# A change to a kernel

A Trainium2 kernel in Tile for eight cores. Each change is traced through the code before it is run; then its result is given, and at the end why.

## The inputs

From the reference program:

~~~python
kernel_name = 'mk_prb_d1_jaxref_r8_732617'
~~~

The reference program's inputs, by name, type and shape, before any split over the cores:

~~~text
L0_attn_x: bfloat16 [4, 1024, 256]
L0_attn_w_qkv: bfloat16 [6144, 256]
L0_attn_w_out: bfloat16 [256, 2048]
L0_ffn_up_kernel: bfloat16 [256, 1024]
L0_ffn_up_bias: bfloat16 [1024]
L0_ffn_down_kernel: bfloat16 [1024, 256]
L0_ffn_down_bias: bfloat16 [256]
~~~

## The kernel

This version passes the check below.

~~~python
import math
import numpy as np
import concourse.bass as bass
import concourse.tile as tile
from concourse import mybir
BF = mybir.dt.bfloat16
F16 = mybir.dt.float16
F32 = mybir.dt.float32
I32 = mybir.dt.int32
U16 = mybir.dt.uint16
ACT = mybir.ActivationFunctionType
ALU = mybir.AluOpType
AX = mybir.AxisListType
S = 1024
D = 256
HD = 128
NH = 8
SCALE = 1.0 / math.sqrt(HD)
SHIFT = 16.0
ORDER = [(h, q) for h in range(5) for q in range(2)] + [(h, q) for q in range(2) for h in range(5, 8)]
def input_shard_spec():
    b = ("core_a", "core_b")
    return {
        "L0_attn_x": (b, None, None),
        "L0_attn_w_out": (None, "hbm"),
        "L0_ffn_up_kernel": (None, "hbm"),
        "L0_ffn_up_bias": ("hbm",),
        "L0_ffn_down_kernel": ("hbm", None),
    }
def _tables():
    import ml_dtypes
    inv = 1.0 / 10000.0 ** (np.arange(0, HD, 2, dtype=np.float64) / HD)
    pos = np.arange(S).reshape(128, 8).T.reshape(-1)
    f = np.outer(inv, pos.astype(np.float64))
    cos = np.concatenate([np.cos(f), np.cos(f)], 0)
    sin = np.concatenate([np.sin(f), -np.sin(f)], 0)
    return [np.eye(128).astype(ml_dtypes.bfloat16)] + [a.astype(np.float16) for a in (np.eye(128), cos, sin)]
def kernel(tc, ins, outs):
    nc = tc.nc
    out = outs[0]
    x, wqkv, wout = ins["L0_attn_x"], ins["L0_attn_w_qkv"], ins["L0_attn_w_out"]
    upk, upb = ins["L0_ffn_up_kernel"], ins["L0_ffn_up_bias"]
    dnk, dnb = ins["L0_ffn_down_kernel"], ins["L0_ffn_down_bias"]
    eye_d, eyeh_d, cos_d, sin_d = [
        nc.inline_tensor(a, name=n) for a, n in zip(_tables(), ("eye_c", "eyeh_c", "cos_c", "sin_c"))
    ]
    from contextlib import ExitStack
    with ExitStack() as st:
        cst = st.enter_context(tc.sbuf_pool(name="cst", bufs=1))
        shr = st.enter_context(tc.sbuf_pool(name="shr", bufs=1))
        shr2 = st.enter_context(tc.sbuf_pool(name="shr2", bufs=1))
        work = st.enter_context(tc.sbuf_pool(name="work", bufs=2))
        pps = st.enter_context(tc.sbuf_pool(name="pp", bufs=2))
        ps_s = st.enter_context(tc.psum_pool(name="ps_s", bufs=2))
        ps_o = st.enter_context(tc.psum_pool(name="ps_o", bufs=1))
        ps_m = st.enter_context(tc.psum_pool(name="ps_m", bufs=2))
        V, A, P, G = nc.vector, nc.scalar, nc.tensor, nc.gpsimd
        A.preload_act_table_set("natural_log_exp_and_others")
        x_sb = cst.tile([128, 8, D], BF, name="x_sb")
        xr = x[0].rearrange("(p t) d -> p t d", p=128)
        eye = cst.tile([128, 128], BF, name="eye")
        eyeh = cst.tile([128, 128], F16, name="eyeh")
        cos = cst.tile([128, S], F16, name="cos")
        sin = cst.tile([128, S], F16, name="sin")
        nc.sync.dma_start(out=x_sb[:, 0:4], in_=xr[:, 0:4])
        nc.scalar.dma_start(out=eye[:], in_=eye_d[:])
        nc.sync.dma_start(out=x_sb[:, 4:8], in_=xr[:, 4:8])
        nc.scalar.dma_start(out=eyeh[:], in_=eyeh_d[:])
        pid = nc.sync.partition_id()
        half = pid % 2
        w_sb = shr2.tile([128, 24, D], BF, name="w_sb", offset=0)
        def load_w(g, a, b):
            nc.sync.dma_start(
                out=w_sb[:, g * 8 + a : g * 8 + b],
                in_=wqkv[bass.ds(half * 1024 + g * 2048 + a * 128, (b - a) * 128), :].rearrange(
                    "(t p) d -> p t d", p=128
                ),
            )
        load_w(0, 0, 1)
        load_w(1, 0, 1)
        nc.sync.dma_start(out=sin[:], in_=sin_d[:])
        nc.sync.dma_start(out=cos[:], in_=cos_d[:])
        load_w(2, 0, 4)
        load_w(1, 1, 4)
        load_w(0, 1, 4)
        load_w(2, 4, 8)
        load_w(1, 4, 8)
        load_w(0, 4, 8)
        ff = cst.tile([128, 2048], BF, name="ff")
        nc.sync.dma_start(
            out=ff[:, 0:1024].rearrange("p (t n) -> p t n", t=2),
            in_=upk[:, :].rearrange("(t p) n -> p t n", p=128),
        )
        nc.sync.dma_start(
            out=ff[:, 1024:2048].rearrange("p (t n) -> p t n", t=4),
            in_=dnk[:, :].rearrange("(t p) n -> p t n", p=128),
        )
        wo_sb = cst.tile([128, 2, 1024], BF, name="wo_sb")
        nc.sync.dma_start(out=wo_sb[:], in_=wout[:, :].rearrange("(t p) n -> p t n", p=128))
        ub_b = cst.tile([128, 4], BF, name="ub_b")
        with nc.allow_non_contiguous_dma("bias"):
            nc.gpsimd.dma_start(out=ub_b[:], in_=upb[:].rearrange("(t p) -> p t", p=128))
        db_b = cst.tile([128, D], BF, name="db_b")
        nc.gpsimd.dma_start(out=db_b[:], in_=dnb[:].partition_broadcast(128))
        ub = cst.tile([128, 4], F32, name="ub")
        nc.gpsimd.tensor_copy(ub[:], ub_b[:])
        shift = cst.tile([128, 1], F32, name="shift")
        nc.gpsimd.memset(shift[:], -SHIFT)
        eps = cst.tile([128, 1], F32, name="eps")
        nc.gpsimd.memset(eps[:], 1e-5)
        st.enter_context(
            tc.manual_schedule(
                engines={
                    mybir.EngineType.PE,
                    mybir.EngineType.Activation,
                    mybir.EngineType.DVE,
                    mybir.EngineType.Pool,
                }
            )
        )
        st6 = cst.tile([128, 8, 6], F32, name="st6")
        mv = cst.tile([128, 8, 2], F32, name="mv")
        lnv = cst.tile([128, 8], F32, name="lnv")
        rstd = cst.tile([128, 8], F32, name="rstd")
        xn = cst.tile([128, 8, D], F16, name="xn")
        xnT = cst.tile([128, 2, S], F16, name="xnT")
        wT = cst.tile([128, 24, 2, 128], BF, name="wT")
        v_sb = cst.tile([128, 8, NH, 130], F16, name="v_sb")
        G.memset(v_sb[:, :, :, 128:129], 1.0)
        qk = cst.tile([128, 2 * NH, S], F16, name="qk")
        oT = cst.tile([128, NH, S], F16, name="oT")
        rcp = cst.tile([128, NH, 8], F32, name="rcp")
        woT = cst.tile([128, NH, D], BF, name="woT")
        hT = cst.tile([128, 4, S], BF, name="hT")
        yres = cst.tile([128, 8, D], F32, name="yres")
        ysend = cst.tile([128, 8, D], BF, name="ysend")
        fq = cst.tile([128, 2048], BF, name="fq")
        sums = cst.tile([128, 2, 4], F32, name="sums")
        junk = cst.tile([128, D], BF, name="junk")
        def ln_stats():
            for t in range(4):
                V.bn_stats(st6[:, t], x_sb[:, t])
            for t in range(4):
                V.bn_aggr(mv[:, t], st6[:, t])
            for t in range(4):
                A.activation(junk[:], x_sb[:, 4 + t], ACT.Copy, accum_out=sums[:, 0, t : t + 1])
                A.activation(junk[:], x_sb[:, 4 + t], ACT.Square, accum_out=sums[:, 1, t : t + 1])
                if t == 1:
                    ln_rstd(0)
                    ln_apply(0)
            sl = slice(4, 8)
            V.tensor_scalar(mv[:, sl, 0], sums[:, 0], 1.0 / D, None, ALU.mult)
            V.tensor_tensor(lnv[:, sl], mv[:, sl, 0], mv[:, sl, 0], ALU.mult)
            V.scalar_tensor_tensor(
                mv[:, sl, 1], sums[:, 1], 1.0 / D, lnv[:, sl], ALU.mult, ALU.subtract
            )
            ln_rstd(4)
            ln_apply(4)
        def ln_rstd(t0):
            sl = slice(t0, t0 + 4)
            A.activation(lnv[:, sl], mv[:, sl, 1], ACT.Ln, bias=eps[:])
            A.activation(rstd[:, sl], lnv[:, sl], ACT.Exp, scale=-0.5)
        def ln_apply(t0):
            for t in range(t0, t0 + 4):
                V.tensor_scalar(
                    xn[:, t], x_sb[:, t], mv[:, t, 0:1], rstd[:, t : t + 1], ALU.subtract, ALU.mult
                )
        def xn_transpose(t0):
            pt = ps_m.tile([128, 2, 4, 128], F16, name="pt", tag="m")
            for t in range(4):
                for d in range(2):
                    P.transpose(pt[:, d, t], xn[:, t0 + t, d * 128 : (d + 1) * 128], eyeh[:])
            src = pt[:].rearrange("p d t c -> p d (t c)")
            V.tensor_copy(xnT[:, 0, t0 * 128 : t0 * 128 + 512], src[:, 0])
            A.activation(xnT[:, 1, t0 * 128 : t0 * 128 + 512], src[:, 1], ACT.Copy)
        def residual():
            for t in range(8):
                G.tensor_tensor(yres[:, t], x_sb[:, t], db_b[:], ALU.add)
            G.tensor_scalar(yres[:], yres[:], 0.5, None, ALU.mult)
        def w_transpose(tiles, eng):
            pt = ps_m.tile([128, 4, 2, 128], BF, name="pt", tag="m")
            for i, o in enumerate(tiles):
                for d in range(2):
                    P.transpose(pt[:, i, d], w_sb[:, o, d * 128 : (d + 1) * 128], eye[:])
            step = tiles[1] - tiles[0] if len(tiles) > 1 else 1
            if all(tiles[i] == tiles[0] + i * step for i in range(len(tiles))):
                runs = [(0, len(tiles), tiles[0], step)]
            else:
                runs = [(i, 2, tiles[i], tiles[i + 1] - tiles[i]) for i in range(0, len(tiles), 2)]
            for i, n, o, sp in runs:
                dst, src = wT[:, o : o + (n - 1) * sp + 1 : sp], pt[:, i : i + n]
                if eng is A:
                    A.activation(dst, src, ACT.Copy)
                else:
                    V.tensor_copy(dst, src)
        def v_proj(g, t):
            pv = ps_m.tile([128, 512], F32, name="pv", tag="m")
            for d in range(2):
                P.matmul(
                    pv[:],
                    lhsT=xnT[:, d, t * 128 : (t + 1) * 128],
                    rhs=wT[:, 16 + g * 4 : 20 + g * 4, d, :],
                    start=d == 0,
                    stop=d == 1,
                )
            A.activation(
                v_sb[:, t, g * 4 : g * 4 + 4, 0:128],
                pv[:].rearrange("p (h e) -> p h e", h=4),
                ACT.Copy,
            )
        raws = {}
        def qk_proj(o, n):
            if o not in raws:
                raws[o] = work.tile([128, S], F16, name="raw", tag="raw")
            pq = ps_m.tile([128, 512], F32, name="pq", tag="m")
            for d in range(2):
                P.matmul(
                    pq[:],
                    lhsT=wT[:, o, d, :],
                    rhs=xnT[:, d, n * 512 : (n + 1) * 512],
                    start=d == 0,
                    stop=d == 1,
                )
            A.activation(raws[o][:, n * 512 : (n + 1) * 512], pq[:], ACT.Copy)
        def rope(o, sl, eng):
            raw = raws[o]
            w = sl.stop - sl.start
            rot = work.tile([128, S], F16, name="rot", tag="rot")
            cs = work.tile([128, S], F16, name="cs", tag="cs")
            V.tensor_tensor(rot[0:64, :w], raw[64:128, sl], sin[64:128, sl], ALU.mult)
            V.tensor_tensor(rot[64:128, :w], raw[0:64, sl], sin[0:64, sl], ALU.mult)
            eng.tensor_tensor(cs[:, :w], raw[:, sl], cos[:, sl], ALU.mult)
            eng.tensor_tensor(qk[:, o, sl], cs[:, :w], rot[:, :w], ALU.add)
        s_of, p_of, o_of = {}, {}, {}
        def unit(i):
            return ORDER[i // 4] + (i % 4,)
        def scores(i):
            h, qb, p = unit(i)
            if p == 0:
                p_of[h, qb] = pps.tile([128, 8, 512], BF, name="pT", tag="pT")
            s = ps_s.tile([128, 2, 512], F32, name="s", tag="s")
            for j in range(2):
                kt = 2 * p + j
                P.matmul(
                    s[:, j],
                    lhsT=qk[:, NH + h, kt * 128 : (kt + 1) * 128],
                    rhs=qk[:, h, qb * 512 : (qb + 1) * 512],
                    start=True,
                    stop=True,
                )
            A.activation(
                p_of[h, qb][:, 2 * p : 2 * p + 2], s[:], ACT.Exp, bias=shift[:], scale=SCALE
            )
        def values(i):
            h, qb, p = unit(i)
            if p == 0:
                o_of[h, qb] = ps_o.tile([128, 2, 512], F32, name="po", tag="po")
            po, pT = o_of[h, qb], p_of[h, qb]
            for j in range(2):
                kt = 2 * p + j
                for qt in range(4):
                    c = (qt % 2) * 129
                    P.matmul(
                        po[:, qt // 2, c : c + 129],
                        lhsT=pT[:, kt, qt * 128 : (qt + 1) * 128],
                        rhs=v_sb[:, kt, h, 0:129],
                        start=(kt == 0 and qt % 2 == 0),
                        stop=(kt == 7),
                        skip_group_check=True,
                    )
            if p == 3:
                normalize(h, qb)
        on_of = {}
        def normalize(h, qb):
            pov = o_of[h, qb][:, :, 0:258].rearrange("p b (q e) -> p b q e", e=129)
            r = rcp[:, h, qb * 4 : qb * 4 + 4].rearrange("p (b q) -> p b q", b=2)
            V.reciprocal(r, pov[:, :, :, 128])
            on = on_of[h, qb] = work.tile([128, 4, 128], F16, name="on", tag="on")
            V.tensor_tensor(
                on[:].rearrange("p (b q) e -> p b q e", b=2),
                pov[:, :, :, 0:128],
                r.unsqueeze(3).to_broadcast([128, 2, 2, 128]),
                ALU.mult,
            )
        def o_transpose(h, qb):
            pt = ps_m.tile([128, 4, 128], F16, name="pt", tag="m")
            for qt in range(4):
                P.transpose(pt[:, qt], on_of[h, qb][:, qt], eyeh[:])
            dst = oT[:, h, qb * 512 : (qb + 1) * 512]
            src = pt[:].rearrange("p a b -> p (a b)")
            if ORDER.index((h, qb)) < 9:
                A.activation(dst, src, ACT.Copy)
            else:
                V.tensor_copy(dst, src)
        def wo_transpose(g):
            pt = ps_m.tile([128, 4, 2, 128], BF, name="pt", tag="m")
            for i in range(4):
                for n in range(2):
                    h = g * 4 + i
                    P.transpose(pt[:, i, n], wo_sb[:, n, h * 128 : (h + 1) * 128], eye[:])
            V.tensor_copy(woT[:, g * 4 : g * 4 + 4], pt[:].rearrange("p a b c -> p a (b c)"))
        def quantize_ops():
            T = shr.tile([128, 64, 32], BF, name="qT", offset=0)
            X = shr.tile([128, 64, 32], BF, name="qX", offset=4096)
            B = shr.tile([128, 64, 32], BF, name="qA", offset=8192)
            N = shr.tile([128, 64, 32], BF, name="qN", offset=12288)
            L = shr.tile([128, 64, 32], BF, name="qL", offset=16384)
            am = cst.tile([128, 64], F32, name="am")
            sc = cst.tile([128, 64], F32, name="sc")
            rs = cst.tile([128, 64], F32, name="rs")
            u = lambda ap: ap.bitcast(U16)
            ops = []
            for c in range(4):
                b = slice(16 * c, 16 * c + 16)
                f = slice(512 * c, 512 * c + 512)
                t, x_, a, n, l = T[:, b], X[:, b], B[:, b], N[:, b], L[:, b]
                am_, sc_, rs_ = am[:, b], sc[:, b], rs[:, b]
                bc = lambda ap: ap.unsqueeze(2).to_broadcast([128, 16, 32])
                ops += [
                    lambda t=t, f=f: V.transpose(t.rearrange("p a b -> p (a b)"), ff[:, f]),
                    lambda t=t, am_=am_: V.tensor_reduce(
                        am_, t, AX.X, ALU.max, apply_absolute_value=True
                    ),
                    lambda am_=am_: V.tensor_scalar(am_, am_, 1e-30, None, ALU.max),
                    lambda am_=am_, sc_=sc_: V.tensor_scalar(
                        sc_.bitcast(I32), am_.bitcast(I32), 0x7F800000, None, ALU.bitwise_and
                    ),
                    lambda sc_=sc_: V.tensor_scalar(sc_, sc_, 0.25, None, ALU.mult),
                    lambda sc_=sc_, rs_=rs_: V.reciprocal(rs_, sc_),
                    lambda x_=x_, t=t, rs_=rs_: V.tensor_tensor(x_, t, bc(rs_), ALU.mult),
                    lambda x_=x_, a=a: V.tensor_scalar(u(a), u(x_), 0x7FFF, None, ALU.bitwise_and),
                    lambda n=n, a=a: V.tensor_scalar(u(n), u(a), 32.0, None, ALU.add),
                    lambda n=n: V.tensor_scalar(u(n), u(n), 0x7FC0, None, ALU.bitwise_and),
                    lambda n=n: V.tensor_scalar(n, n, 1.0, 6.0, ALU.max, ALU.min),
                    lambda l=l, a=a: V.tensor_scalar(l, a, 0.25, 0.5, ALU.is_ge, ALU.mult),
                    lambda a=a: V.tensor_scalar(a, a, 0.75, 0.5, ALU.is_ge, ALU.mult),
                    lambda l=l, a=a: V.tensor_tensor(l, l, a, ALU.add),
                    lambda n=n, l=l: V.scalar_tensor_tensor(n, n, -1.0, l, ALU.add, ALU.add),
                    lambda x_=x_: V.tensor_scalar(u(x_), u(x_), 0x8000, None, ALU.bitwise_and),
                    lambda n=n, x_=x_: V.tensor_tensor(u(n), u(n), u(x_), ALU.bitwise_or),
                    lambda t=t, n=n, sc_=sc_: V.tensor_tensor(t, n, bc(sc_), ALU.mult),
                    lambda t=t, f=f: V.transpose(fq[:, f], t.rearrange("p a b -> p (a b)")),
                ]
            return ops
        upq = fq[:, 0:1024].rearrange("p (t n) -> p t n", t=2)
        dnq = fq[:, 1024:2048].rearrange("p (t n) -> p t n", t=4)
        def ffn_up(f, n):
            ph = ps_m.tile([128, 512], F32, name="ph", tag="m")
            for d in range(2):
                P.matmul(
                    ph[:],
                    lhsT=upq[:, d, f * 128 : (f + 1) * 128],
                    rhs=xnT[:, d, n * 512 : (n + 1) * 512],
                    start=d == 0,
                    stop=d == 1,
                )
            A.activation(
                hT[:, f, n * 512 : (n + 1) * 512], ph[:], ACT.Gelu_apprx_tanh, bias=ub[:, f : f + 1]
            )
        def project(t, heads, ffn, dst):
            py = ps_m.tile([128, D], F32, name="py", tag="m")
            ts_ = slice(t * 128, (t + 1) * 128)
            mm = [(hT[:, f, ts_], dnq[:, f]) for f in range(4 if ffn else 0)]
            mm += [(oT[:, h, ts_], woT[:, h]) for h in heads]
            for k, (a, b) in enumerate(mm):
                P.matmul(py[:], lhsT=a, rhs=b, start=k == 0, stop=k == len(mm) - 1)
            V.tensor_tensor(dst[:, t], py[:], yres[:, t], ALU.add)
        every = [
            shr2.tile([128, 8, 4 * D], BF, name="every0", offset=0),
            shr.tile([128, 8, 4 * D], BF, name="every1", offset=0),
        ]
        osum = cst.tile([128, 4, 4, D], BF, name="osum")
        groups = [list(range(8))]
        def send(c):
            with tc.collective(replica_groups=groups, shared_outs=[every[c][:]], sems=1) as cc:
                (recv,) = cc.sems
                cc.remote_dma_broadcast_einops(
                    every[c][:],
                    ysend[:, c * 4 : c * 4 + 4].rearrange("p a b -> p (a b)"),
                    remote_sem=recv,
                    repeat="R p f -> S p R f",
                )
                cc.wait_inc(recv, 16, acquire=[every[c][:]])
        def combine(c, b):
            V.tensor_tensor(
                osum[:, b].rearrange("p a b -> p (a b)"),
                every[c][:, 2 * b],
                every[c][:, 2 * b + 1],
                ALU.add,
            )
            nc.sync.dma_start(
                out=out[b].rearrange("(p t) d -> p t d", p=128)[:, c * 4 : c * 4 + 4], in_=osum[:, b]
            )
        w_transpose([0, 8], A)
        ln_stats()
        xn_transpose(0)
        qk_proj(NH, 0)
        rope(NH, slice(0, 512), V)
        qk_proj(0, 0)
        rope(0, slice(0, 512), V)
        w_transpose([16, 17, 18, 19], A)
        xn_transpose(4)
        qk_proj(NH, 1)
        rope(NH, slice(512, 1024), V)
        v_proj(0, 0)
        v_proj(0, 1)
        scores(0)
        w_transpose([1, 9, 2, 10], A)
        qk_proj(0, 1)
        rope(0, slice(512, 1024), V)
        v_proj(0, 2)
        v_proj(0, 3)
        scores(1)
        fill = {i: [] for i in range(64)}
        late = {i: [] for i in range(64)}
        fill[1] += [lambda: v_proj(0, 4), lambda: v_proj(0, 5)]
        fill[2] += [lambda: v_proj(0, 6), lambda: v_proj(0, 7)]
        for h, s0 in ((1, 0), (2, 6), (3, 14), (4, 22), (5, 26), (6, 30), (7, 34)):
            for k, o in enumerate((NH + h, h)):
                for n in range(2):
                    fill[s0 + 2 * k + n] += [lambda o=o, n=n: qk_proj(o, n)]
                late[s0 + 2 * k + 1] += [
                    lambda o=o, e=V if h == 1 else G: rope(o, slice(0, S), e)
                ]
        fill[9] += [lambda: w_transpose([20, 21, 22, 23], A)]
        fill[12] += [lambda: w_transpose([3, 11, 4, 12], A)]
        fill[20] += [lambda: w_transpose([5, 13, 6, 14], A)]
        fill[28] += [lambda: w_transpose([7, 15], A)]
        for t, i in enumerate((10, 11, 12, 13, 18, 19, 20, 21)):
            fill[i] += [lambda t=t: v_proj(1, t)]
        for u in range(15):
            h, qb = ORDER[u]
            fill[4 * u + 5] += [lambda h=h, qb=qb: o_transpose(h, qb)]
        late[38] += [residual]
        fill[38] += [lambda: wo_transpose(0)]
        fill[39] += [lambda: wo_transpose(1)]
        qops = quantize_ops()
        i = 4
        while qops:
            for _ in range(3 if i % 4 == 0 else 2):
                if qops:
                    late[i] += [qops.pop(0)]
            i += 1
        for t in range(4, 8):
            fill[43 + t] += [lambda t=t: project(t, [], True, yres)]
        for t in range(4):
            fill[54 + t] += [lambda t=t: project(t, range(NH), True, ysend)]
        fill[58] += [lambda: send(0)]
        for t in range(4, 8):
            fill[55 + t] += [lambda t=t: project(t, range(4, 7 if t >= 7 else 6), False, yres)]
        W = 44
        for i in range(64):
            if i == W:
                ffn_up(0, 0)
                values(W)
                project(4, range(4), False, yres)
                ffn_up(1, 0)
                values(W + 1)
                for k, t in ((2, 5), (3, 6), (4, 7)):
                    ffn_up(k % 4, k // 4)
                    project(t, range(4), False, yres)
                ffn_up(1, 1)
                scores(W + 2)
                ffn_up(2, 1)
                ffn_up(3, 1)
                scores(W + 3)
                for f in fill[W] + fill[W + 1] + late[W] + late[W + 1]:
                    f()
                continue
            if i == W + 1:
                continue
            if i + 2 < 64:
                scores(i + 2)
            for f in fill[i]:
                f()
            values(i)
            for f in late[i]:
                f()
        o_transpose(7, 1)
        for t in range(4, 8):
            project(t, [7] if t >= 7 else [6, 7], False, ysend)
        send(1)
        for c in range(2):
            for b in range(4):
                combine(c, b)
~~~

## The check

Each version is built for the chip and then run in the instruction-level simulator with its race detector on. The run must end, and the outputs must be finite and agree with the reference within bounds. A version can fail by a data race, a semaphore race, a deadlock, NaN or inf, wrong values, a read of memory that it has not written, or a refusal by the build. The simulator fills memory that was never written with NaN and refuses most reads of bytes that still belong to an earlier tile. Tile gives a tile its slot at its first write; tiles of one tag take their slots in the order in which the code first writes them, while other ready work may be reordered; a deadlock over slots is found when the kernel is built.

## Change 1, to the kernel above

~~~diff
--- before.py
+++ after.py
@@ -3,6 +3,7 @@
 import concourse.bass as bass
 import concourse.tile as tile
 from concourse import mybir
+from concourse.replica_groups import get_cc_xor_peer_info
 BF = mybir.dt.bfloat16
 F16 = mybir.dt.float16
 F32 = mybir.dt.float32
@@ -49,6 +50,7 @@
         cst = st.enter_context(tc.sbuf_pool(name="cst", bufs=1))
         shr = st.enter_context(tc.sbuf_pool(name="shr", bufs=1))
         shr2 = st.enter_context(tc.sbuf_pool(name="shr2", bufs=1))
+        shr3 = st.enter_context(tc.sbuf_pool(name="shr3", bufs=1))
         work = st.enter_context(tc.sbuf_pool(name="work", bufs=2))
         pps = st.enter_context(tc.sbuf_pool(name="pp", bufs=2))
         ps_s = st.enter_context(tc.psum_pool(name="ps_s", bufs=2))
@@ -99,11 +101,11 @@
         nc.sync.dma_start(out=wo_sb[:], in_=wout[:, :].rearrange("(t p) n -> p t n", p=128))
         ub_b = cst.tile([128, 4], BF, name="ub_b")
         with nc.allow_non_contiguous_dma("bias"):
-            nc.gpsimd.dma_start(out=ub_b[:], in_=upb[:].rearrange("(t p) -> p t", p=128))
+            nc.sync.dma_start(out=ub_b[:], in_=upb[:].rearrange("(t p) -> p t", p=128))
         db_b = cst.tile([128, D], BF, name="db_b")
-        nc.gpsimd.dma_start(out=db_b[:], in_=dnb[:].partition_broadcast(128))
+        nc.sync.dma_start(out=db_b[:], in_=dnb[:].partition_broadcast(128))
         ub = cst.tile([128, 4], F32, name="ub")
-        nc.gpsimd.tensor_copy(ub[:], ub_b[:])
+        db_h = cst.tile([128, D], F32, name="db_h")
         shift = cst.tile([128, 1], F32, name="shift")
         nc.gpsimd.memset(shift[:], -SHIFT)
         eps = cst.tile([128, 1], F32, name="eps")
@@ -124,9 +126,11 @@
         rstd = cst.tile([128, 8], F32, name="rstd")
         xn = cst.tile([128, 8, D], F16, name="xn")
         xnT = cst.tile([128, 2, S], F16, name="xnT")
-        wT = cst.tile([128, 24, 2, 128], BF, name="wT")
+        wT = shr3.tile([128, 24, 2, 128], BF, name="wT", offset=0)
         v_sb = cst.tile([128, 8, NH, 130], F16, name="v_sb")
         G.memset(v_sb[:, :, :, 128:129], 1.0)
+        G.tensor_copy(ub[:], ub_b[:])
+        G.tensor_scalar(db_h[:], db_b[:], 0.5, None, ALU.mult)
         qk = cst.tile([128, 2 * NH, S], F16, name="qk")
         oT = cst.tile([128, NH, S], F16, name="oT")
         rcp = cst.tile([128, NH, 8], F32, name="rcp")
@@ -135,27 +139,13 @@
         yres = cst.tile([128, 8, D], F32, name="yres")
         ysend = cst.tile([128, 8, D], BF, name="ysend")
         fq = cst.tile([128, 2048], BF, name="fq")
-        sums = cst.tile([128, 2, 4], F32, name="sums")
-        junk = cst.tile([128, D], BF, name="junk")
-        def ln_stats():
-            for t in range(4):
+        def ln_stats(t0, n):
+            for t in range(t0, t0 + n):
                 V.bn_stats(st6[:, t], x_sb[:, t])
-            for t in range(4):
+        def ln_aggr(t0):
+            for t in range(t0, t0 + 4):
                 V.bn_aggr(mv[:, t], st6[:, t])
-            for t in range(4):
-                A.activation(junk[:], x_sb[:, 4 + t], ACT.Copy, accum_out=sums[:, 0, t : t + 1])
-                A.activation(junk[:], x_sb[:, 4 + t], ACT.Square, accum_out=sums[:, 1, t : t + 1])
-                if t == 1:
-                    ln_rstd(0)
-                    ln_apply(0)
-            sl = slice(4, 8)
-            V.tensor_scalar(mv[:, sl, 0], sums[:, 0], 1.0 / D, None, ALU.mult)
-            V.tensor_tensor(lnv[:, sl], mv[:, sl, 0], mv[:, sl, 0], ALU.mult)
-            V.scalar_tensor_tensor(
-                mv[:, sl, 1], sums[:, 1], 1.0 / D, lnv[:, sl], ALU.mult, ALU.subtract
-            )
-            ln_rstd(4)
-            ln_apply(4)
+            ln_rstd(t0)
         def ln_rstd(t0):
             sl = slice(t0, t0 + 4)
             A.activation(lnv[:, sl], mv[:, sl, 1], ACT.Ln, bias=eps[:])
@@ -171,12 +161,11 @@
                 for d in range(2):
                     P.transpose(pt[:, d, t], xn[:, t0 + t, d * 128 : (d + 1) * 128], eyeh[:])
             src = pt[:].rearrange("p d t c -> p d (t c)")
-            V.tensor_copy(xnT[:, 0, t0 * 128 : t0 * 128 + 512], src[:, 0])
-            A.activation(xnT[:, 1, t0 * 128 : t0 * 128 + 512], src[:, 1], ACT.Copy)
-        def residual():
-            for t in range(8):
-                G.tensor_tensor(yres[:, t], x_sb[:, t], db_b[:], ALU.add)
-            G.tensor_scalar(yres[:], yres[:], 0.5, None, ALU.mult)
+            dst = xnT[:, :, t0 * 128 : t0 * 128 + 512]
+            A.activation(dst[:, 0], src[:, 0], ACT.Copy)
+            V.tensor_copy(dst[:, 1], src[:, 1])
+        def residual(t):
+            V.scalar_tensor_tensor(yres[:, t], x_sb[:, t], 0.5, db_h[:], ALU.mult, ALU.add)
         def w_transpose(tiles, eng):
             pt = ps_m.tile([128, 4, 2, 128], BF, name="pt", tag="m")
             for i, o in enumerate(tiles):
@@ -222,15 +211,15 @@
                     stop=d == 1,
                 )
             A.activation(raws[o][:, n * 512 : (n + 1) * 512], pq[:], ACT.Copy)
-        def rope(o, sl, eng):
+        def rope(o, sl, ce, ae):
             raw = raws[o]
             w = sl.stop - sl.start
             rot = work.tile([128, S], F16, name="rot", tag="rot")
             cs = work.tile([128, S], F16, name="cs", tag="cs")
             V.tensor_tensor(rot[0:64, :w], raw[64:128, sl], sin[64:128, sl], ALU.mult)
             V.tensor_tensor(rot[64:128, :w], raw[0:64, sl], sin[0:64, sl], ALU.mult)
-            eng.tensor_tensor(cs[:, :w], raw[:, sl], cos[:, sl], ALU.mult)
-            eng.tensor_tensor(qk[:, o, sl], cs[:, :w], rot[:, :w], ALU.add)
+            ce.tensor_tensor(cs[:, :w], raw[:, sl], cos[:, sl], ALU.mult)
+            ae.tensor_tensor(qk[:, o, sl], cs[:, :w], rot[:, :w], ALU.add)
         s_of, p_of, o_of = {}, {}, {}
         def unit(i):
             return ORDER[i // 4] + (i % 4,)
@@ -251,14 +240,13 @@
             A.activation(
                 p_of[h, qb][:, 2 * p : 2 * p + 2], s[:], ACT.Exp, bias=shift[:], scale=SCALE
             )
-        def values(i):
+        def values(i, qts=range(4), kts=None):
             h, qb, p = unit(i)
             if p == 0:
                 o_of[h, qb] = ps_o.tile([128, 2, 512], F32, name="po", tag="po")
             po, pT = o_of[h, qb], p_of[h, qb]
-            for j in range(2):
-                kt = 2 * p + j
-                for qt in range(4):
+            for kt in kts or (2 * p, 2 * p + 1):
+                for qt in qts:
                     c = (qt % 2) * 129
                     P.matmul(
                         po[:, qt // 2, c : c + 129],
@@ -268,26 +256,32 @@
                         stop=(kt == 7),
                         skip_group_check=True,
                     )
-            if p == 3:
+            if p == 3 and len(qts) == 4:
                 normalize(h, qb)
         on_of = {}
-        def normalize(h, qb):
-            pov = o_of[h, qb][:, :, 0:258].rearrange("p b (q e) -> p b q e", e=129)
-            r = rcp[:, h, qb * 4 : qb * 4 + 4].rearrange("p (b q) -> p b q", b=2)
+        def normalize(h, qb, banks=(0, 1)):
+            n, b0 = len(banks), banks[0]
+            pov = o_of[h, qb][:, b0 : b0 + n, 0:258].rearrange("p b (q e) -> p b q e", e=129)
+            r = rcp[:, h, qb * 4 + 2 * b0 : qb * 4 + 2 * (b0 + n)].rearrange(
+                "p (b q) -> p b q", b=n
+            )
             V.reciprocal(r, pov[:, :, :, 128])
-            on = on_of[h, qb] = work.tile([128, 4, 128], F16, name="on", tag="on")
+            if (h, qb) not in on_of:
+                on_of[h, qb] = work.tile([128, 4, 128], F16, name="on", tag="on")
+            on = on_of[h, qb]
             V.tensor_tensor(
-                on[:].rearrange("p (b q) e -> p b q e", b=2),
+                on[:, 2 * b0 : 2 * (b0 + n)].rearrange("p (b q) e -> p b q e", b=n),
                 pov[:, :, :, 0:128],
-                r.unsqueeze(3).to_broadcast([128, 2, 2, 128]),
+                r.unsqueeze(3).to_broadcast([128, n, 2, 128]),
                 ALU.mult,
             )
-        def o_transpose(h, qb):
+        def o_transpose(h, qb, qts=range(4)):
             pt = ps_m.tile([128, 4, 128], F16, name="pt", tag="m")
-            for qt in range(4):
+            for qt in qts:
                 P.transpose(pt[:, qt], on_of[h, qb][:, qt], eyeh[:])
-            dst = oT[:, h, qb * 512 : (qb + 1) * 512]
-            src = pt[:].rearrange("p a b -> p (a b)")
+            a, b = qts[0], qts[-1] + 1
+            dst = oT[:, h, qb * 512 + a * 128 : qb * 512 + b * 128]
+            src = pt[:, a:b].rearrange("p a b -> p (a b)")
             if ORDER.index((h, qb)) < 9:
                 A.activation(dst, src, ACT.Copy)
             else:
@@ -365,52 +359,91 @@
             for k, (a, b) in enumerate(mm):
                 P.matmul(py[:], lhsT=a, rhs=b, start=k == 0, stop=k == len(mm) - 1)
             V.tensor_tensor(dst[:, t], py[:], yres[:, t], ALU.add)
-        every = [
-            shr2.tile([128, 8, 4 * D], BF, name="every0", offset=0),
-            shr.tile([128, 8, 4 * D], BF, name="every1", offset=0),
+        every0 = shr2.tile([128, 8, 4 * D], BF, name="every0", offset=0)
+        every1 = [
+            shr.tile([128, 8, 2 * D], BF, name=f"every1{c}", offset=8192 * c) for c in range(2)
         ]
-        osum = cst.tile([128, 4, 4, D], BF, name="osum")
+        osum0 = shr3.tile([128, 4, 4, D], BF, name="osum0", offset=0)
+        osum1 = shr3.tile([128, 2, 4, 2, D], BF, name="osum1", offset=8192)
+        outv = [out[b].rearrange("(p t) d -> p t d", p=128) for b in range(4)]
         groups = [list(range(8))]
-        def send(c):
-            with tc.collective(replica_groups=groups, shared_outs=[every[c][:]], sems=1) as cc:
+        def send0():
+            with tc.collective(replica_groups=groups, shared_outs=[every0[:]], sems=1) as cc:
                 (recv,) = cc.sems
                 cc.remote_dma_broadcast_einops(
-                    every[c][:],
-                    ysend[:, c * 4 : c * 4 + 4].rearrange("p a b -> p (a b)"),
+                    every0[:],
+                    ysend[:, 0:4].rearrange("p a b -> p (a b)"),
                     remote_sem=recv,
                     repeat="R p f -> S p R f",
                 )
-                cc.wait_inc(recv, 16, acquire=[every[c][:]])
-        def combine(c, b):
+                cc.wait_inc(recv, 16, acquire=[every0[:]])
+        def combine0(b):
             V.tensor_tensor(
-                osum[:, b].rearrange("p a b -> p (a b)"),
-                every[c][:, 2 * b],
-                every[c][:, 2 * b + 1],
+                osum0[:, b].rearrange("p a b -> p (a b)"),
+                every0[:, 2 * b],
+                every0[:, 2 * b + 1],
                 ALU.add,
             )
-            nc.sync.dma_start(
-                out=out[b].rearrange("(p t) d -> p t d", p=128)[:, c * 4 : c * 4 + 4], in_=osum[:, b]
+            nc.sync.dma_start(out=outv[b][:, 0:4], in_=osum0[:, b])
+        def route(arm, r):
+            me = arm.logical - arm.logical % 8 + r
+            return get_cc_xor_peer_info(me, r, node_id_4=arm.node_id_4)
+        def send1(cc):
+            for arm in tc.SwitchCoreId([mybir.EngineType.Pool], n=128):
+                r = arm.logical % 8
+                if r == 0:
+                    n = sum(bin(route(arm, k).peer_dma_mask).count("1") for k in range(1, 8))
+                    cc.wait_entry_barrier(synchronizes=[])
+                    for c in range(2):
+                        cc.wait_inc(cc.sems[c], n, acquire=[every1[c][:]])
+                else:
+                    to = route(arm, r)
+                    for c in range(2):
+                        cc.remote_dma(
+                            every1[c][:, r],
+                            ysend[:, 4 + 2 * c : 6 + 2 * c].rearrange("p a b -> p (a b)"),
+                            remote_sem=cc.sems[c],
+                            pid=to.peer_pid,
+                            routing_id=to.peer_routing_id,
+                            dma_engine_mask=to.peer_dma_mask,
+                        )
+        def combine1(c, b):
+            mine = ysend[:, 4 + 2 * c : 6 + 2 * c].rearrange("p a b -> p (a b)")
+            V.tensor_tensor(
+                osum1[:, c, b].rearrange("p a b -> p (a b)"),
+                mine if b == 0 else every1[c][:, 2 * b],
+                every1[c][:, 2 * b + 1],
+                ALU.add,
+            )
+            (nc.sync if b % 2 else nc.scalar).dma_start(
+                out=outv[b][:, 4 + 2 * c : 6 + 2 * c], in_=osum1[:, c, b]
             )
         w_transpose([0, 8], A)
-        ln_stats()
+        ln_stats(0, 4)
+        ln_aggr(0)
+        ln_stats(4, 2)
+        ln_apply(0)
         xn_transpose(0)
+        ln_stats(6, 2)
+        ln_aggr(4)
+        ln_apply(4)
         qk_proj(NH, 0)
-        rope(NH, slice(0, 512), V)
         qk_proj(0, 0)
-        rope(0, slice(0, 512), V)
+        rope(NH, slice(0, 512), V, V)
+        xn_transpose(4)
         w_transpose([16, 17, 18, 19], A)
-        xn_transpose(4)
+        rope(0, slice(0, 512), G, V)
         qk_proj(NH, 1)
-        rope(NH, slice(512, 1024), V)
         v_proj(0, 0)
+        rope(NH, slice(512, 1024), V, V)
         v_proj(0, 1)
         scores(0)
+        scores(1)
+        v_proj(0, 2)
+        qk_proj(0, 1)
+        rope(0, slice(512, 1024), V, V)
         w_transpose([1, 9, 2, 10], A)
-        qk_proj(0, 1)
-        rope(0, slice(512, 1024), V)
-        v_proj(0, 2)
         v_proj(0, 3)
-        scores(1)
         fill = {i: [] for i in range(64)}
         late = {i: [] for i in range(64)}
         fill[1] += [lambda: v_proj(0, 4), lambda: v_proj(0, 5)]
@@ -420,7 +453,7 @@
                 for n in range(2):
                     fill[s0 + 2 * k + n] += [lambda o=o, n=n: qk_proj(o, n)]
                 late[s0 + 2 * k + 1] += [
-                    lambda o=o, e=V if h == 1 else G: rope(o, slice(0, S), e)
+                    lambda o=o, e=V if h == 1 else G: rope(o, slice(0, S), e, e)
                 ]
         fill[9] += [lambda: w_transpose([20, 21, 22, 23], A)]
         fill[12] += [lambda: w_transpose([3, 11, 4, 12], A)]
@@ -431,7 +464,8 @@
         for u in range(15):
             h, qb = ORDER[u]
             fill[4 * u + 5] += [lambda h=h, qb=qb: o_transpose(h, qb)]
-        late[38] += [residual]
+        for t in range(8):
+            late[39 + t // 2] += [lambda t=t: residual(t)]
         fill[38] += [lambda: wo_transpose(0)]
         fill[39] += [lambda: wo_transpose(1)]
         qops = quantize_ops()
@@ -445,7 +479,7 @@
             fill[43 + t] += [lambda t=t: project(t, [], True, yres)]
         for t in range(4):
             fill[54 + t] += [lambda t=t: project(t, range(NH), True, ysend)]
-        fill[58] += [lambda: send(0)]
+        fill[58] += [send0]
         for t in range(4, 8):
             fill[55 + t] += [lambda t=t: project(t, range(4, 7 if t >= 7 else 6), False, yres)]
         W = 44
@@ -473,13 +507,27 @@
                 scores(i + 2)
             for f in fill[i]:
                 f()
-            values(i)
+            if i < 62:
+                values(i)
+            elif i == 62:
+                values(62, range(0, 2))
+            else:
+                values(63, range(0, 2))
+                normalize(7, 1, (0,))
+                values(63, range(2, 4), range(4, 8))
+                normalize(7, 1, (1,))
             for f in late[i]:
                 f()
-        o_transpose(7, 1)
-        for t in range(4, 8):
-            project(t, [7] if t >= 7 else [6, 7], False, ysend)
-        send(1)
+        with tc.collective(
+            replica_groups=groups, shared_outs=[every1[0][:], every1[1][:]], sems=2
+        ) as cc:
+            for c in range(2):
+                o_transpose(7, 1, range(2 * c, 2 * c + 2))
+                for t in (4 + 2 * c, 5 + 2 * c):
+                    project(t, [7] if t >= 7 else [6, 7], False, ysend)
+            send1(cc)
+        for b in range(4):
+            combine0(b)
         for c in range(2):
             for b in range(4):
-                combine(c, b)
+                combine1(c, b)
~~~

### Trace

1. The hunks in order.
 - Import of `get_cc_xor_peer_info`.
 - New pool `shr3`.
 - `ub_b` and `db_b` loads move to the sync queue; `ub` copy moves; new `db_h` F32.
 - `wT` moves to `shr3` offset 0.
 - `sums` and `junk` go; LN uses `bn_stats` for all eight tiles.
 - `xn_transpose` swaps its evacuating engines; `residual(t)` goes to DVE.
 - `rope` takes two engines; `values` takes `qts`, `kts`; `normalize` takes banks; `o_transpose` takes `qts`.
 - `every1` becomes two 8192-byte tiles in `shr`; `osum0`, `osum1` go in `shr3`.
 - `send1` replaces the second broadcast by a switch on core id, with two semaphores; `combine0`, `combine1` are new.
 - The prologue is reordered, `residual` is spread over trips 39 to 42, and the tail is split.

2. Space. `wT` is 24·2·128·2 = 12288 bytes, `osum0` is 4·4·256·2 = 8192 and `osum1` is 2·4·2·256·2 = 8192 at 8192, so `shr3` needs 16384. Gone from `cst`: 12288 + 8192 + 512 + 32. Added: 1024 for `db_h`. The sum is 16384 + 1024 − 21024 = −3616, so space shrinks. `shr` still ends at `qL`, 20480.

3. Bias loads. Both transfers keep BF to BF, so no cast is asked of the hardware descriptor path. `G.tensor_copy(ub[:], ub_b[:])` and `G.tensor_scalar(db_h[:], db_b[:], 0.5, ...)` use SBUF only. Could Pool, now waiting for late loads, block those loads? The sync loads ahead of them read DRAM and wait on no compute. Pool is only delayed.

4. LN. `ln_stats(0, 4)` fills `st6` 0..3 and `ln_aggr(0)` writes `mv` 0..3 and calls `ln_rstd(0)`; then `ln_apply(0)` reads `rstd` 0..3. For 4..7, `ln_stats(4, 2)` and `ln_stats(6, 2)` precede `ln_aggr(4)` and `ln_apply(4)`. Every element has a writer, and no printed line still reads `sums`.

5. Prologue order. Are the operands of `scores(0)` and `scores(1)` ready? They take key tiles 0..3 (columns 0..511 of `qk[8]`) and queries 0..511 of `qk[0]`. `rope(NH, slice(0, 512), V, V)` and `rope(0, slice(0, 512), G, V)` come first. `scores(2)` on trip 0 needs columns 512..767 of `qk[8]`, from the rope of 512..1024. Values on trips 0 and 1 need `v_proj(0, 0..3)`, all before the loop; trips 2 and 3 are fed by `fill[1]` and `fill[2]`. `w_transpose([1, 9, 2, 10], A)` precedes trip 0's `qk_proj(9, 0)`.

6. Could the reordering make a slot cycle? Tag `m` has two slots. PE order is w(0,8), xn(0), q8, q0, xn(4), w(16..), q8b, v0, v1, s0. ACT evacuates in that order, with the Ln/Exp of half two after the first xn copy. DVE copies xn(0) before `ln_apply(4)`, and xn(4) after the first rope. The rope of head 0 waits for Pool, which waits for `raws[0]` and loads. `raw` keeps exactly o = 8 and o = 0 in two slots until their second halves finish. For `rot` and `cs`, the third rope takes the first rope's slots, already consumed. Each wait points backwards, so there is no cycle.

7. `residual(t)`. 0.5·x + 0.5·bias equals the former (x + bias)·0.5. The last pair runs on trip 42; the first reader of `yres` is `project(4, range(4), False, yres)` on trip 44. The value and order hold.

8. Split tail. Unit 62 is head 7, block 1, p = 2: `values(62, range(0, 2))` adds kt 4, 5 to qt 0, 1, in bank 0 of `po`. On 63, kt 6, 7 finish bank 0; `normalize(7, 1, (0,))` reads bank 0. Then `values(63, range(2, 4), range(4, 8))` adds kt 4..7 to bank 1. Does any of these raise `start`? It needs `kt == 0`, so no bits are cleared, and earlier trips left kt 0..3 in bank 1. DVE reads bank 0 while PE writes bank 1; the Trainium skill's PSUM page says different banks do not collide. `rcp` slices are 4..5 and 6..7, and `on` is allocated once.

9. `o_transpose(7, 1, range(2c, 2c+2))` writes and reads only pt slots 2c, 2c+1. Tokens for c = 0 are 512..767, which are t = 4, 5; for c = 1, t = 6, 7. `project` reads just those. This closes.

10. Overlays. `osum0` and `osum1[0]` overlap `wT`, whose last readers are projections near trip 37; they share one pool, so the release orders them. `every1[0]` covers `qT` and `qX`, and `every1[1]` covers `qA` and `qN`, whose operations end well before the tail.

11. `send1`, core by core. For r = 3: `route(arm, 3)` has `me = arm.logical - 3 + 3`, which is the core itself, and the xor with 3 gives core 0 of the group. So core 3 sends its two pieces to slot 3 of core 0. r = 1..7 all do so. For r = 0: `wait_entry_barrier`, then `cc.wait_inc(cc.sems[c], n, acquire=[every1[c][:]])`, where `route(arm, k)` for k = 1..7 rebuilds each sender's mask and n sums its bits. That fits one increment per used engine. Two semaphores separate the two pieces. The inside of `remote_dma`, including its barrier wait, is not printed.

12. Who writes `every1` on cores 1..7? `combine1` is outside the switch and runs on every core: `mine if b == 0 else every1[c][:, 2 * b]` and `every1[c][:, 2 * b + 1]`. On core 0, slots 1..7 are filled and slot 0 is replaced by `mine`. On core 3, no sender targets it, no arm acquires `every1` there, and the previous broadcast that filled all cores is gone. Does any line guard `combine1` by core id? None does. Trip c = 0, b = 0 reads slot 1 of `every1[0]`, bytes 1024..2047 at offset 0 of `shr`. Those bytes were last written as `qT`.

13. Might it be harmless? If only core 0's output is compared, the garbage on cores 1..7 would not matter to values. The read itself would still happen in the simulator, and the check refuses most reads of bytes belonging to an earlier tile. Only an unprinted behaviour, such as the collective's `shared_outs` counting as a write on every core, would hide it.

14. Combine outputs. `outv[b][:, 0:4]`, `[:, 4:6]` and `[:, 6:8]` are disjoint. `osum1` and `every1` operands start at partition 0. Nothing else is found.

15. Weighing. The local rewrites of LN, rope, residual and the split tail all close. The remaining fault does not depend on schedule: on seven cores `combine1` reads `every1` where nothing has arrived, over bytes of the quantizer's tiles. The forecast is a refused read on a core other than core 0, with some doubt because the gather to core 0 is plainly intended and the treatment of `shared_outs` is not printed.

Verdict before the run: it reads memory that it has not written, or goes out of bounds (chance of passing: 37 in 100).

### Result

The version read memory that it had not written, or went out of bounds.

~~~text
concourse.bass_interp.WorkerFailure: Worker process crashed during simulation: 2 (exit code 1), 3 (exit code 1), 4 (exit code 1), 5 (exit code 1), 6 (exit code 1), 7 (exit code 1), 8 (exit code 1)
Worker 2 raised RuntimeError: Attempt to read data for sbuf tensor every10_181 (id: 37) accessed memory that's potentially conflicting with
- qT_329 (line 297, id: 52)
(The other workers' errors are in this exception's `raised`, and on stderr.)
~~~

## Trying a fix

Step 12 found it: `every10` is `every1[0]`, the conflicting bytes are `qT`, and workers 2 to 8 are likely cores 1 to 7. The repair must deliver both pieces to all cores; `mine` must yield to slot 0, since it is contribution 0 only on core 0.

~~~diff
--- before.py
+++ after.py
@@ -386,31 +386,17 @@
             )
             nc.sync.dma_start(out=outv[b][:, 0:4], in_=osum0[:, b])
-        def route(arm, r):
-            me = arm.logical - arm.logical % 8 + r
-            return get_cc_xor_peer_info(me, r, node_id_4=arm.node_id_4)
         def send1(cc):
-            for arm in tc.SwitchCoreId([mybir.EngineType.Pool], n=128):
-                r = arm.logical % 8
-                if r == 0:
-                    n = sum(bin(route(arm, k).peer_dma_mask).count("1") for k in range(1, 8))
-                    cc.wait_entry_barrier(synchronizes=[])
-                    for c in range(2):
-                        cc.wait_inc(cc.sems[c], n, acquire=[every1[c][:]])
-                else:
-                    to = route(arm, r)
-                    for c in range(2):
-                        cc.remote_dma(
-                            every1[c][:, r],
-                            ysend[:, 4 + 2 * c : 6 + 2 * c].rearrange("p a b -> p (a b)"),
-                            remote_sem=cc.sems[c],
-                            pid=to.peer_pid,
-                            routing_id=to.peer_routing_id,
-                            dma_engine_mask=to.peer_dma_mask,
-                        )
+            for c in range(2):
+                cc.remote_dma_broadcast_einops(
+                    every1[c][:],
+                    ysend[:, 4 + 2 * c : 6 + 2 * c].rearrange("p a b -> p (a b)"),
+                    remote_sem=cc.sems[c],
+                    repeat="R p f -> S p R f",
+                )
+                cc.wait_inc(cc.sems[c], 16, acquire=[every1[c][:]])
         def combine1(c, b):
-            mine = ysend[:, 4 + 2 * c : 6 + 2 * c].rearrange("p a b -> p (a b)")
             V.tensor_tensor(
                 osum1[:, c, b].rearrange("p a b -> p (a b)"),
-                mine if b == 0 else every1[c][:, 2 * b],
+                every1[c][:, 2 * b],
                 every1[c][:, 2 * b + 1],
                 ALU.add,
~~~

Each broadcast fills all eight slots of its piece on every core, and 8 senders times 2 gives the declared 16 on each semaphore. `combine1` then reads only acquired bytes, with no new space. The two pieces, their overlays and the split tail stay. The risk is two broadcasts in one collective, a form not printed before, or a fault in `combine1` hidden so far. The familiar form of each push weighs toward a pass. Chance of passing: 84 in 100.

The patched version passed the check.

The pass confirms that broadcasting both pieces, with every core acquiring both tiles, closes the refused read; the patched version was not run on a chip. It cures the fault, giving up the gather to core 0 and the local operand `mine` while keeping the two pieces, two semaphores and split tail. The pass does not show whether the second half on cores 1 to 7 is compared, nor prove the unused peer routing. The try says that the repair must deliver both pieces to all cores, which goes too far: running `combine1` on core 0 alone would also remove the refused read and keep the gather, but it serves only if the second half on the other cores is not wanted, and it was not run.

## Why change 1 failed

The rule comes from the check: the simulator refuses most reads of bytes that still belong to an earlier tile. Before the change, `send(1)` filled the second-half buffer on every core, and its `wait_inc` acquired it there, so each core's later reads waited for arrived data.

On a chip, cores 1 to 7 of the failing version would read stale bytes into their own second-half outputs, while core 0's result would not use them: for core 0 the fault is the checker's only (not run).

The trace in hindsight. Step 12 decided it, and its byte range recounts correctly; step 15's count of seven cores agrees with the seven failed workers. Step 11 rested on the left-out bodies of `get_cc_xor_peer_info` and `remote_dma`, and the printed lines of the patched version call neither. The failing result settles step 13's doubt about `shared_outs`: it does not count as a write on a core that receives nothing. Step 13's other question, whether core 0's output alone is compared, stays open, since the patched version supplies the data on all eight cores.

To carry over. When a broadcast to all cores becomes a gather to one, check every later read that still runs on all cores: on each core that no longer receives, name who writes those bytes, particularly where the buffer overlays an earlier tile.
